# A change to a kernel

A Trainium2 kernel in raw Bass. Each change is traced through the code before it is run; then its result is given, and at the end why.

## The inputs

From the reference program:

~~~python
kernel_name = 'mk_xattn_seq_d2_seqx_r4_21ef65'
~~~

The reference program's inputs, by name, type and shape:

~~~text
x: float32 [4, 512, 320]
ctx_2048: float32 [4, 1024, 512]
fside_S_0: float32 [512]
L0_xattn_W_q: float32 [320, 320]
L0_xattn_W_k: float32 [512, 320]
L0_xattn_W_v: float32 [512, 320]
L0_xattn_W_k_ip: float32 [512, 320]
L0_xattn_W_v_ip: float32 [512, 320]
L0_xattn_W_out: float32 [320, 320]
L0_xattn_b_out: float32 [320]
L1_xattn_Wq: float32 [320, 320]
L1_xattn_Wk: float32 [320, 512]
L1_xattn_Wv: float32 [320, 512]
L1_xattn_Wk_ip: float32 [320, 512]
L1_xattn_Wv_ip: float32 [320, 512]
L1_xattn_Wo: float32 [320, 320]
L1_xattn_bo: float32 [320]
~~~

## The kernel

This version passes the check below. Parts that the changes do not touch are left out, as marked.

~~~python
import math
from collections import Counter, deque
from contextlib import ExitStack
import concourse.bass as bass
from concourse import mybir
ALU = mybir.AluOpType
ACT = mybir.ActivationFunctionType
F32 = mybir.dt.float32
F32R = mybir.dt.float32r
BF16 = mybir.dt.bfloat16
AX_X = mybir.AxisListType.X
P = 128
HEADS = 20
GROUP = 2
RING = 5
EPS = 1e-12
LOWEST = -3.0e38
SEM_SCALE = 0.5
LAG_UNITS = 124
WINDOW = 4
PRODUCTS = 6
IP, TEXT1 = 4, 77
KEY_EDGE = (IP, TEXT1)
Q_RUNS = ((0, 3, 0), (3, 5, 1), (5, 6, 2))
K_RUNS = ((0, 3), (3, 5), (5, 6))
VH = 22
VCOLS = 2 * VH
SEG = 256
V_SLOTS = 2
V1 = 33
CTX_COL = 17
SUM_COL = (16, 32)
P_SLOTS = 4
E_SLOTS = 3
SPACING = 2
BACKLOG = 5
MAX_SPAN = {"lead": (8, 4), "woven": (12, 9), "tail": (8, 14)}
ROWS_BEHIND = {"lead": 1, "woven": 3, "tail": 6}
BATCHES, PARTS = 4, 2
B, SQ, D, E, T = BATCHES * PARTS, 512 // PARTS, 320, 512, 1024
DH = D // HEADS
SCALE = float(DH) ** -0.5
NM = -(-D // P)
NE = E // P
NT = T // P
ST = SQ // P
HS = HEADS * ST
NG = HEADS // GROUP
MW = [min(P, D - P * m) for m in range(NM)]
UNITS = [(layer, b) for layer in range(2) for b in range(B)]
UNIT_KEYS = 2
NU = NT // UNIT_KEYS
PER_GROUP = GROUP * NU
# ... lines 54 to 56 left out
    def add(layer, i):
        k, r = divmod(i, PER_GROUP)
        x = (layer * B + k // NG, k % NG)
        if x not in number:
            number[x] = len(groups)
            groups.append(x)
        units.append((number[x], x[0], x[1] * GROUP + r // NU, r % NU))
# ... lines 64 to 70 left out
    def __init__(self, count):
        self.count = count
class Order:
    def __init__(self):
        self.steps, self.count, self.nth = [], Counter(), {}
        self.job, self.bank, self.bank_turn, self.before = {}, {}, {}, {}
        self.banks = deque(["spare", "score1", "av0", "acc0", "acc1", "acc2", "acc3"])
        self.latest_job = dict.fromkeys(self.banks, -1)
        self.note = {}
    def add(self, *step):
        self.steps.append(step)
        self.nth[step] = self.count[step[0]]
        self.count[step[0]] += 1
    def open_job(self, *key):
        self.banks.rotate(-1)
        bank = self.banks[0]
        self.job[key] = len(self.job)
        self.bank[key] = bank
        self.before[key] = self.latest_job[bank]
        self.latest_job[bank] = self.job[key]
        return self.job[key]
def plan():
# ... lines 93 to 106 left out
    def window_of(n):
        return max(w for w, at in enumerate(windows) if at <= n)
    def phase(n):
        return "lead" if n < woven else "woven" if n < tail else "tail"
    now = [0]
    later, urgent, topq, bgq, current = deque(), deque(), deque(), deque(), []
    done = dict(part=[0, 0], splits=0, vst=0, xout=[0] * NM, ctx=-1, x_in=-1, wo=-1, w=-1)
    pieces, slot_no = deque(), [0]
    def put_off(*steps):
        for step in steps:
            pieces.append((slot_no[0] + 2, step))
    def drain():
        while pieces:
            o.add(*pieces.popleft()[1])
    def settle():
        while later:
            later.popleft()[1]()
# ... lines 124 to 128 left out
        def first():
            o.add("split_hi", u, m, key, i)
        later.append((now[0] + 1, first))
        def lower():
            o.add("lower", u, m, key, i)
            done["part"][i % 2] += 1
            o.note[{"edge": "k"}.get(key[0], key[0]) + "_split", u, m] = tuple(done["part"])
        later.append((now[0] + (2 if phase(now[0]) == "lead" else 3), lower))
    def project_q(u):
        def w_loads():
            o.add("wq_loads", u)
        def w_split():
            o.note["wq_split", u] = done["x_in"]
            o.add("wq_split", u)
            put_off(*[("wq_split_lo", u, i) for i in range(2)])
        def x_loads():
            o.note["x_loads", u] = tuple(done["xout"])
            o.add("x_loads", u)
        def x_split():
            o.note["x_split", u] = done["x_in"]
            o.add("x_split", u)
            put_off(*[("x_split_lo", u, i) for i in range(2)])
        def q_task(m):
            def go():
                drain()
                job = o.open_job("q", u, m)
                for k in range(NM):
                    o.add("q", u, m, k)
                    if k < NM - 1:
                        yield
                done["x_in"] = job
                split(u, m, ("q", u, m))
            return go
# ... lines 162 to 164 left out
        first, second = close(u - B)
        return [w_loads] + first + [w_split] + second + [lambda: None, x_split, Pause(1)] + q
    def project_kv(u):
        layer = UNITS[u][0]
        def loads():
            o.note["kv_loads", u] = max(done["w"], done["ctx"])
            o.add("kv_loads", u)
        tasks = [loads, Pause(3)]
        def k_task(m, half):
            def go():
                job = o.open_job("k", u, m, half)
                for k in range(NE):
                    o.add("k", u, m, half, k)
                    if k < NE - 1:
                        yield
                done["w"] = done["ctx"] = job
                split(u, m, ("k", u, m, half))
            return go
        def edge_task(m):
            def go():
                job = o.open_job("edge", u, m)
                for k in range(NE):
                    o.add("edge", u, m, k)
                    if k < NE - 1:
                        yield
                done["w"] = done["ctx"] = job
                split(u, m, ("edge", u, m))
            return go
        for m in range(NM):
            edge = [(NE, edge_task(m))] if UNITS[u][1] == 0 else []
            tasks += [(NE, k_task(m, 0))] + edge + [(NE, k_task(m, 1))]
        def ip_norm():
            o.open_job("ip_norm", u)
            o.add("ip_norm", u)
        def ip_values():
            done["w"] = done["ctx"] = o.open_job("ip_values", u)
            o.add("ip_values", u)
        def ip_scale():
            o.note["ip_scale", u] = done["w"]
            o.add("ip_scale", u)
        def v_loads():
            o.note["v_loads", u] = done["w"]
            o.add("v_loads", u)
        tasks += [v_loads, Pause(2)]
        if layer == 0:
            tasks += [ip_norm, ip_values, ip_scale]
        def v_task(blk):
            def go():
                job = o.open_job("v", u, blk)
                for k in range(NE):
                    if k == NE - 1:
                        drain()
                    o.add("v", u, blk, k)
                    if k < NE - 1:
                        yield
                put_off(("v_hi", u, blk), ("v_rest", u, blk))
                done["w"] = done["ctx"] = job
                done["vst"] += 1
                o.note["v_done", u] = done["vst"]
            return go
        tasks += [(NE, v_task(blk)) for blk in range(NT if layer == 0 else NT + 1)]
        return tasks
    def load_qk(g):
        o.add("load_qk", g)
    def load_v(g):
        drain()
        o.add("load_v", g)
    def maxima(g):
        def half_task(j, st, half):
            def go():
                o.open_job("max", g, j, st, half)
                o.add("max", g, j, st, half)
            return go
        def rows_task():
            if ("neg_parts", g) not in o.nth:
                settle()
            o.open_job("max_rows", g)
            o.add("max_rows", g)
            rows_done.add(g)
        def neg_task():
            o.add("neg", g)
            later.append((now[0] + 1, lambda: o.add("neg_parts", g)))
            if g < 1:
                rows_task()
            else:
                urgent.append((min(now[0] + ROWS_BEHIND[phase(start_of[g])], max(now[0] + 1, start_of[g] - 5)), rows_task))
        return [half_task(j, st, half) for j in range(GROUP) for st in range(ST) for half in range(2)] + [neg_task]
    def close(u):
        layer, b = UNITS[u]
        def fuse():
            drain()
            o.add("fuse_root", u)
        def fuse_exp(i):
            def go():
                o.add("fuse_exp", u, i)
            return go
        def fuse_probs(i):
            def go():
                o.add("fuse_probs", u, i)
            return go
        def idle():
            pass
        fusing = [fuse, idle] + [fuse_exp(i) for i in range(4)] + [idle] + [fuse_probs(i) for i in range(3)]
        def probs_rows():
            o.open_job("probs_rows", u)
            o.add("probs_rows", u)
        def w_loads():
            o.add("wo_loads", u)
        def w_split():
            drain()
            o.note["wo_split", u] = done["wo"]
            o.add("wo_split", u)
            put_off(*[("wo_split_lo", u, i) for i in range(2)])
        tasks = [w_split]
        if layer == 0:
            tasks.append(probs_rows)
        def turn(m):
            def go():
                o.open_job("turn", u, m)
                steps = ST + 1 if layer == 0 else 1
                for k in range(steps):
                    o.add("turn", u, m, k)
                    if k < steps - 1:
                        yield
            return go
        def residual(m):
            o.add("residual", u, m)
        tasks += [lambda m=m: residual(m) for m in range(NM)]
        tasks += [(ST + 1 if layer == 0 else 1, turn(m)) for m in range(NM)]
        def finish(m):
            def go():
                drain()
                job = o.open_job("finish", u, m)
                for k in range(NM):
                    o.add("finish", u, m, k)
                    if k < NM - 1:
                        yield
                done["wo"] = job
                done["xout"][m] += 1
            return go
        tasks += [(NM, finish(m)) for m in range(NM)]
        return [w_loads] + (fusing if layer == 0 else []) + [Pause(1)], tasks
# ... lines 307 to 322 left out
    def run_all(*tasks):
        bgq.extend(tasks)
        while topq or bgq or current:
            run_step()
    def steps_of(tasks):
        return sum(t[0] if isinstance(t, tuple) else 1 for t in tasks if not isinstance(t, Pause))
# ... lines 329 to 335 left out
        layer = UNITS[u][0]
# ... lines 337 to 343 left out
    def due_of(u):
        return window_of(loads_from[place[(u, 0)]]) - (u < 2 * B - 1)
    def turn_head(u, h):
        if h == 0:
            drain()
        o.open_job("turn_head", u, h)
        o.add("turn_head", u, h)
    wq_loads, x_loads, _, wq_split, x_split, _, *first_q = project_q(0)
    kv_loads, _, *first_kv = project_kv(0)
    first_k, first_v_loads, first_v = first_kv[:3 * NM], first_kv[3 * NM], first_kv[3 * NM + 2:]
# ... lines 354 to 356 left out
    wq_split()
    x_split()
    kv_loads()
    o.add("row_scr")
    first_v_loads()
    o.add("constants")
    run_all(first_q[0], *first_k[0:3])
    settle()
    o.add("constant_parts")
    load_qk(0)
    load_qk(1)
    for c in range(2):
        o.add("fetch", 0, c)
    run_all(*first_v[0:4])
    rest, top, c = first_v[4:], maxima(0), 0
    while rest or top:
        drain()
        o.add("tokens", 0, c)
# ... lines 375 to 378 left out
        rest, top = rest[1:], top[2:] if c > 1 else top
    drain()
    o.add("tokens", 0, c)
    settle()
    drain()
    load_v(0)
    jobs, under_way = [], {}
    def add_job(tasks, deadline, side="q"):
        jobs.append([deadline, deque(tasks), side, 0])
    def unit_done(u):
        layer, b = UNITS[u]
# ... lines 390 to 398 left out
        else:
            first, second = close(u)
            add_job(first + second, window_of(start_of[place[(u, 0)]] + 16 * PER_GROUP * NG // PER_GROUP) if b + 2 < B else len(windows))
    def last_group(deadline, tasks):
        return deadline - sum(t.count for t in tasks if isinstance(t, Pause))
    def job_tasks(g):
        weight = [{"lead": 16, "woven": 20, "tail": 4}[phase(n)] for n in windows]
        total, rate = 0, 0
        for d, tasks, _, ready in sorted(jobs, key=lambda x: x[0]):
# ... lines 408 to 431 left out
        first = window_of(loads_from.get(m * P // (GROUP * DH), 0))
# ... lines 433 to 447 left out
        tasks = maxima(g)
# ... lines 449 to 452 left out
    def score_to(n):
        while scored[0] < min(n, len(chunks) - 1):
            scored[0] += 1
            g = chunks[scored[0]][0]
            while g not in rows_done:
                if not (current or topq or bgq or urgent and urgent[0][0] <= now[0]):
                    forced.append((now[0], g))
                    urgent[0] = (now[0], urgent[0][1])
                run_step()
            o.add("score", scored[0])
    def low_to(n):
        while lowered[0] < min(n, scored[0]):
            lowered[0] += 1
            o.add("low", lowered[0])
    def rows_of(n):
        _, u, h, c = chunks[n]
        if n < 0 or UNITS[u][0] == 0 or c < NU - 1:
            return
        o.add("l1_rows", n)
        urgent.append((n + 3, lambda: turn_head(u, h)))
        if h == HEADS - 1:
            urgent.append((n + 3, lambda: unit_done(u)))
# ... lines 475 to 516 left out
        now[0] = n
        layer, b = UNITS[u]
# ... lines 519 to 600 left out
def cross_attention_pair(nc, a, out):
    o, seq, chunks, tail = plan()
    nth, job, bank_of, before, note = o.nth, o.job, o.bank, o.before, o.note
# ... lines 604 to 632 left out
    with ctx:
        def sb(name, shape, dt=F32):
            return ctx.enter_context(nc.sbuf_tensor(name, shape, dt))
        def psum(name):
            return ctx.enter_context(nc.psum_tensor(name, [P, 512], F32))
        def sem(name):
            return ctx.enter_context(nc.semaphore(name))
        def scratch(name, shape, dt):
            return nc.dram_tensor(name, shape, dt, kind="Internal").ap()
        q_scr = scratch("q_scr", (2 * B, D, 6, SQ), BF16)
        k_scr = scratch("k_scr", (2 * BATCHES, D, 6, T), BF16)
# ... lines 644 to 657 left out
        w_text = sb("w_text", [P, NE, D + IP])
        w_ip = sb("w_ip", [P, NE, D])
# ... lines 660 to 662 left out
        ctx_t = sb("ctx_t", [P, NE, T])
        tok_stage = sb("tok_stage", [P, 2, E])
        tok_v = sb("tok_v", [P, NT, 2, SEG + 2 * VCOLS], F32R)
# ... lines 666 to 674 left out
        MR = GROUP * ST
# ... lines 676 to 688 left out
        part_bf = sb("part_bf", [P, 2, 3, 512], BF16)
        v_f = sb("v_f", [P, 2, D + IP])
        v_stage = sb("v_stage", [P, 2, HEADS, VCOLS], F32R)
# ... lines 692 to 694 left out
        ip_sq = sb("ip_sq", [P, NE, IP])
        ip_n = sb("ip_n", [P, 2, IP])
        ip_rep = sb("ip_rep", [P, NE, HEADS, IP])
# ... lines 698 to 701 left out
        FUSED, TURNED = HS * IP, NM * SQ
# ... lines 703 to 705 left out
        acc_all = ctx.enter_context(nc.psum_tensor("acc", [P, 4, 512], F32))
# ... lines 707 to 714 left out
        s_mem = sem("memsets_done")
        s_x = sem("x_loaded")
        s_wq = sem("wq_loaded")
        s_wk = sem("wk_loaded")
        s_ctx = sem("ctx_loaded")
        s_edge = sem("edge_ctx_loaded")
        s_wv = sem("wv_loaded")
        s_wo = sem("wo_loaded")
# ... lines 723 to 728 left out
        s_v0 = [sem(f"v_beside_tokens_loaded{i}") for i in range(2)]
# ... lines 730 to 732 left out
        s_part = [sem(f"part_stored{i}") for i in range(2)]
# ... lines 734 to 739 left out
        s_bg = sem("job_in_psum")
# ... lines 741 to 753 left out
        s_v1 = sem("v_hi_done")
        s_v2 = sem("v_ones_done")
        s_v3 = sem("v_lo_done")
# ... lines 757 to 765 left out
        s_ipsq = sem("ip_squares_done")
        s_ipsc = sem("ip_scale_steps")
        s_iprep = sem("ip_rep_done")
        x_nth = {s[1]: i for i, s in enumerate([s for s in o.steps if s[0] == "x_split"])}
        unit_nth = {s[1]: i for i, s in enumerate([s for s in o.steps if s[0] == "x_loads"])}
        wq_nth = {s[1]: i for i, s in enumerate([s for s in o.steps if s[0] == "wq_loads"])}
        wo_nth = {s[1]: i for i, s in enumerate([s for s in o.steps if s[0] == "wo_loads"])}
        turn_nth = {s[1:3]: i for i, s in enumerate([s for s in o.steps if s[0] == "turn" and s[3] == (ST if UNITS[s[1]][0] == 0 else 0)])}
        kv_unit_nth = {s[1]: i for i, s in enumerate([s for s in o.steps if s[0] == "kv_loads"])}
# ... lines 775 to 787 left out
        v_nth = {key: i for i, key in enumerate([key for key in job if key[0] == "v"])}
# ... lines 789 to 811 left out
        def columns_of(key):
            if key[0] == "q":
                return 0, SQ
            layer = UNITS[key[1]][0]
            if key[0] == "edge":
                return 0, B // PARTS * KEY_EDGE[layer]
            return (TEXT1 if layer and key[3] == 0 else 0), (512 - IP if layer == 0 and key[3] else 512)
        part_sums, part_waits = [[0], [0]], {}
        for s in [s for s in o.steps if s[0] == "lower"]:
            part_waits[s[4]] = part_sums[s[4] % 2][-1]
            part_sums[s[4] % 2].append(part_sums[s[4] % 2][-1] + 16 * (3 * B // PARTS if s[3][0] == "edge" else 3))
        key_weights, key_sum = {}, 0
        for u in kv_unit_nth:
            key_sum += 32 if UNITS[u][1] == 0 else 16
            key_weights[u] = key_sum
        edge_nth = {u: i for i, u in enumerate(u for u in kv_unit_nth if UNITS[u][1] == 0)}
        edge_ctx = [ctx_ip_edge[:], heads_out[1].rearrange("p s h v -> p (s h v)")[:, 0:NE * (B // PARTS) * TEXT1].rearrange("p (c n) -> p c n", c=NE)]
        def v_weights(u):
            return (first_v_text, first_v_ip) if u == 0 else (w_text, w_ip)
        def kv_unit(u):
            return u - UNITS[u][1] % PARTS
        def batch_of(u):
            return UNITS[u][1] // PARTS
        def queries_of(u):
            at = SQ * (UNITS[u][1] % PARTS)
            return slice(at, at + SQ)
        COMBINED = (4, 8)
        LOW_SPLITS = {"wq_split_lo": "wq_split", "x_split_lo": "x_split", "wo_split_lo": "wo_split"}
        SPLITS = {"wq_split": ("wq", w_q_raw, w_q, wq_nth), "x_split": ("x", x_raw, x_in, x_nth), "wo_split": ("wo", w_o_raw, w_o, wo_nth)}
        LOADED = {"wq": s_wq, "x": s_x, "wo": s_wo}
        def rows_of_chunks(x):
            return [x[:, 0:NM - 1, :], x[0:MW[NM - 1], NM - 1, :]]
        def ring_of(g):
            return g % RING
# ... lines 846 to 850 left out
        free_before_load, v_free, v_turn = {}, {}, {}
# ... lines 852 to 858 left out
        def bc(v, n):
            return v.rearrange("p (x o) -> p x o", o=1).broadcast_to([P, v.shape[1], n])
        block = ctx.enter_context(nc.Block())
        @block.tensor
        def _(e):
            def bank_free(*key):
                name = bank_of[key]
                if before[key] >= 0:
                    e.wait_ge(*out_of_psum[before[key]])
                if name in ("acc2", "acc3") and heads_passed:
                    e.wait_ge(s_sq, ST * heads_passed)
                return bank[name]
            heads_passed = 0
            for s in o.steps:
# ... lines 873 to 890 left out
                elif kind == "mix":
# ... lines 892 to 904 left out
                    if s2 == 0 and h == 0 and b % PARTS == 0:
                        e.wait_ge(s_toklo, NT * (b // PARTS) + c + 1)
                    if first:
                        turn = ST * heads0[n] + s2
                        if turn >= 2:
                            e.wait_ge(s_sq, turn - 1)
                        for i in (2 * s2, 2 * s2 + 1):
                            if note["head", n][f"acc{i}"] >= 0 and h % GROUP == 0:
                                e.wait_ge(*out_of_psum[note["head", n][f"acc{i}"]])
                        if s2 == 0:
                            e.wait_ge(s_v0[seg], 32 * (v_turn[g] // 2 + 1))
                    if not last:
                        e.matmul(out_a[:, 0:SEG + VCOLS], p_hi, tok_v[0:kk, c, seg, v_lo:v_lo + SEG + VCOLS], start=first, stop=False)
                        e.matmul(out_b[:, t0:t0 + SEG], p_hi, tok_v[0:kk, c, 1 - seg, VCOLS:VCOLS + SEG], start=first, stop=False)
# ... lines 919 to 969 left out
                elif kind == "max_rows":
                    g = s[1]
                    layer = UNITS[seq[g][0]][0]
                    n_rows = 96 + 3 * (layer + 1)
                    e.wait_ge(s_neg, nth["neg_parts", g] + 1)
                    if nth[s] == 0:
                        e.wait_ge(s_mem, 9)
                    bg = bank_free(*s)
                    for r in range(MR):
                        mm = e.matmul(bg[0:n_rows, r * P:(r + 1) * P], row_parts[:, layer, r, 0:n_rows], ident_bf[:], start=True, stop=True)
                    mm.then_inc(s_bg, 1)
                elif kind == "q":
                    _, u, m, k = s
# ... lines 983 to 991 left out
                    if k == NM - 1:
                        mm.then_inc(s_bg, 1)
                elif kind == "k":
                    _, u, m, half, k = s
                    layer, w, t0 = UNITS[u][0], MW[m], 512 * half
                    key = ("k", u, m, half)
                    lo, hi = columns_of(key)
                    if k == 0:
                        if m == 0 and half == 0:
                            e.wait_ge(s_ctx, 16 * (kv_unit_nth[u] + 1))
                            e.wait_ge(s_wk, key_weights[u])
                        bank_free(*key)
                    mm = e.matmul(bank[bank_of[key]][0:w, lo:hi], (w_ip if layer else w_text)[:, k, P * m:P * m + w], ctx_t[:, k, t0 + lo:t0 + hi],
                                  start=(k == 0), stop=(k == NE - 1))
                    if k == NE - 1:
                        mm.then_inc(s_bg, 1)
                elif kind == "edge":
                    _, u, m, k = s
                    layer, w = UNITS[u][0], MW[m]
                    key = ("edge", u, m)
                    lo, hi = columns_of(key)
                    if k == 0:
                        e.wait_ge(s_edge, 16 * (B // PARTS) * (edge_nth[u] + 1))
                        bank_free(*key)
                    mm = e.matmul(bank[bank_of[key]][0:w, lo:hi], (w_text if layer else w_ip)[:, k, P * m:P * m + w], edge_ctx[layer][:, k, :],
                                  start=(k == 0), stop=(k == NE - 1))
                    if k == NE - 1:
                        mm.then_inc(s_bg, 1)
                elif kind == "ip_norm":
                    u = s[1]
                    e.wait_ge(s_ipsq, ip_nth[u] + 1)
                    e.wait_ge(s_mem, 3)
                    bg = bank_free(*s)
                    for k in range(NE):
                        mm = e.matmul(bg[:, 0:IP], ones[:], ip_sq[:, k, :], start=(k == 0), stop=(k == NE - 1))
                    mm.then_inc(s_bg, 1)
                elif kind == "ip_values":
                    u = s[1]
                    e.wait_ge(s_iprep, ip_nth[u] + 1)
                    e.wait_ge(s_wv, 32 * (v_unit_nth[u] + 1))
                    bg = bank_free(*s)
                    for k in range(NE):
                        mm = e.matmul(bg[0:HEADS * IP, 0:D], ip_rep[:, k, :, :].rearrange("p h n -> p (h n)"),
                                      v_weights(u)[1][:, k, :], start=(k == 0), stop=(k == NE - 1))
                    mm.then_inc(s_bg, 1)
                elif kind == "v":
                    _, u, blk, k = s
# ... lines 1039 to 1108 left out
        def _(e):
            sq_count = 0
            for s in o.steps:
# ... lines 1112 to 1143 left out
                elif kind in SPLITS:
# ... lines 1145 to 1151 left out
                    if note[s] >= 0:
                        e.wait_ge(s_bg, note[s] + 1)
                    for h, f in zip(rows_of_chunks(hi), rows_of_chunks(raw)):
                        e.activation(h, f, ACT.Copy).then_inc(s_hi[name], 1)
                elif kind == "max_rows":
                    g = s[1]
                    layer, slot = UNITS[seq[g][0]][0], ring_of(g)
                    rows = slice(96, 96 + 3 * (layer + 1))
                    e.wait_ge(s_bg, job[s] + 1)
                    e.activation(q_ring[rows, slot, :, :].rearrange("p j t -> p (j t)"), bank[bank_of[s]][rows, :], ACT.Copy).then_inc(s_rows, 1)
                elif kind == "tokens":
                    _, b, c = s
                    e.wait_ge(s_tok[c % 2], 16 * (NT // 2 * b + c // 2 + 1))
                    if b:
                        e.wait_ge(s_main, tok_last[b - 1, c] + 1)
                    e.activation(tok_v[:, c, :, VCOLS:VCOLS + SEG], tok_stage[:, c % 2, :].rearrange("p (x y) -> p x y", x=2),
                                 ACT.Copy).then_inc(s_tokhi, 1)
                elif kind == "l1_rows":
                    n = s[1]
                    g, u, h, c = chunks[n]
                    e.wait_ge(s_main, n + 1)
                    if s in out_side_free:
                        e.wait_ge(s_bg, out_side_free[s] + 1)
                    e.activation(out_rows[0:2 * V1, h % 2, :], bank[out_name[u, h]][0:2 * V1, 0:SQ], ACT.Copy).then_inc(s_out, 1)
                elif kind == "ip_norm":
                    u = s[1]
# ... lines 1178 to 1187 left out
        def _(e):
            for s in o.steps:
# ... lines 1190 to 1203 left out
                elif kind == "constant_parts":
                    e.wait_ge(s_const, 64)
                    e.tensor_scalar(text_rows[:], ip_rows[:], -1.0, 1.0, ALU.mult, ALU.add).then_inc(s_mem, 1)
                    e.tensor_copy(ident_bf[:], ident[:]).then_inc(s_mem, 1)
                elif kind == "low":
# ... lines 1209 to 1214 left out
                elif kind == "split":
                    _, u, m, key, i = s
                    w, (lo, hi) = MW[m], columns_of(key)
                    f = part_f[0:w, i % 2, lo:hi]
                    e.wait_ge(s_bg, job[key] + 1)
                    if i >= 2:
                        e.wait_ge(s_part[i % 2], part_waits[i])
                    e.tensor_copy(f, bank[bank_of[key]][0:w, lo:hi]).then_inc(s_free, 1)
                elif kind == "split_hi":
                    _, u, m, key, i = s
                    w, (lo, hi) = MW[m], columns_of(key)
                    e.wait_ge(*out_of_psum[job[key]])
                    e.tensor_copy(part_bf[0:w, i % 2, 0, lo:hi], part_f[0:w, i % 2, lo:hi]).then_inc(s_h0, 1)
                elif kind == "lower":
                    _, u, m, key, i = s
                    w, (lo, hi) = MW[m], columns_of(key)
                    e.wait_ge(s_r, i + 1)
                    e.tensor_copy(part_bf[0:w, i % 2, 1, lo:hi], part_r[0:w, i % 2, lo:hi]).then_inc(s_h1, 1)
                elif kind == "ip_norm":
                    u = s[1]
                    ip_cols = ctx_t[:, :, T - IP:T]
                    e.wait_ge(s_ctx, 16 * (kv_unit_nth[u] + 1))
                    e.tensor_tensor(ip_sq[:], ip_cols, ip_cols, ALU.mult).then_inc(s_ipsq, 1)
                    e.wait_ge(s_bg, job[s] + 1)
                    e.tensor_copy(ip_n[:, 0, :], bank[bank_of[s]][:, 0:IP]).then_inc(s_free, 1)
                elif kind == "ip_scale":
# ... lines 1241 to 1244 left out
                    e.wait_ge(s_ipsc, i0 + 1)
                    e.reciprocal(ip_n[:, 1, :], ip_n[:, 0, :]).then_inc(s_ipsc, 1)
                    e.wait_ge(s_ipsc, i0 + 2)
                    e.wait_ge(s_bg, note[s] + 1)
                    e.tensor_tensor(v_weights(u)[0][:, :, D:D + IP], ctx_t[:, :, T - IP:T],
                                    ip_n[:, 1:2, :].broadcast_to([P, NE, IP]), ALU.mult).then_inc(s_ipsc, 1)
                elif kind == "ip_values":
                    u = s[1]
                    ip_cols = ctx_t[:, :, T - IP:T]
                    e.tensor_copy(ip_rep[:], ip_cols.rearrange("p c (o n) -> p c o n", o=1).broadcast_to([P, NE, HEADS, IP])).then_inc(s_iprep, 1)
                    e.wait_ge(s_bg, job[s] + 1)
                    if ip_nth[u] == 0:
                        e.wait_ge(s_const, 64)
                    e.tensor_tensor(v_block[:, batch_of(u) % 2, :], bank[bank_of[s]][0:HEADS * IP, 0:D], head_block[:], ALU.mult).then_inc(s_free, 1)
                elif kind == "v" and s[3] == NE - 1:
                    _, u, blk, _ = s
# ... lines 1261 to 1266 left out
                    one = ones_col if layer == 0 or 0 < blk < NT else (ip_rows if blk == 0 else text_rows)
                    e.wait_ge(s_bg, job[key] + 1)
                    if i >= 2:
                        e.wait_ge(s_vout[i % 2], 16 * (i // 2))
                    if i == 0:
                        e.wait_ge(s_const, 64)
                        e.wait_ge(s_mem, 6)
                    e.tensor_scalar(f[:, 0:n], bank[bank_of[key]][0:w, 0:n], one[0:w, 0:1], None, ALU.mult).then_inc(s_free, 1)
                elif kind == "v_hi":
                    _, u, blk = s
# ... lines 1277 to 1280 left out
                    if UNITS[u][0] == 1:
                        e.tensor_copy(v_stage[:, i % 2, :, 0:DH], f[:, 0:D].rearrange("p (h d) -> p h d", d=DH)).then_inc(s_v1, 1)
                    else:
                        v4 = v_pairs[:, i % 2]
                        e.tensor_copy(v4[:, :, 1:3, 0:DH], f[:, 0:D].rearrange("p (x j d) -> p x j d", j=2, d=DH)).then_inc(s_v1, 1)
                        ctx_ip = f[:, D:D + IP].rearrange("p (a b n) -> p a b n", a=1, b=1).broadcast_to([P, HEADS // 2, 2, IP])
                        e.tensor_copy(v4[:, :, 1:3, CTX_COL:CTX_COL + IP], ctx_ip).then_inc(s_vc, 1)
                elif kind == "v_rest":
# ... lines 1289 to 1292 left out
                    if UNITS[u][0] == 1:
                        e.tensor_copy(v_stage[:, i % 2, :, 2 * DH:2 * DH + 1],
                                      one[:, 0:1].rearrange("p (a b) -> p a b", a=1).broadcast_to([P, HEADS, 1])).then_inc(s_v2, 1)
                    else:
                        v4, v4f = v_pairs[:, i % 2], v_pairs.bitcast(F32)[:, i % 2]
# ... lines 1298 to 1514 left out
        def _(e):
            for s in o.steps:
# ... lines 1517 to 1548 left out
                elif kind == "kv_loads":
                    u = s[1]
                    layer = UNITS[u][0]
                    if note[s] >= 0:
                        e.wait_ge(s_bg, note[s] + 1)
                    first = UNITS[u][1] == 0
                    if layer == 0 or first:
                        e.dma_start(w_text[:, :, 0:D], a[f"wk{layer}"].rearrange("(c p) n -> p c n", p=P)).then_inc(s_wk, 16)
                    e.dma_start(ctx_t[:], a["ctxT"][batch_of(u)].rearrange("(c p) t -> p c t", p=P)).then_inc(s_ctx, 16)
                    if layer == 1 or first:
                        e.dma_start(w_ip[:], a[f"wkip{layer}"].rearrange("(c p) n -> p c n", p=P)).then_inc(s_wk, 16)
                    if first:
                        n = KEY_EDGE[layer]
                        t0 = 0 if layer else T - IP
                        for batch in range(B // PARTS):
                            e.dma_start(edge_ctx[layer][:, :, n * batch:n * batch + n],
                                        a["ctxT"][batch, :, t0:t0 + n].rearrange("(c p) t -> p c t", p=P)).then_inc(s_edge, 16)
                elif kind == "v_loads":
                    u = s[1]
                    layer = UNITS[u][0]
# ... lines 1569 to 1571 left out
                    else:
                        e.wait_ge(s_bg, note[s] + 1)
                    e.dma_start(v_text[:, :, 0:D], a[f"wv{layer}"].rearrange("(c p) n -> p c n", p=P)).then_inc(s_wv, 16)
                    e.dma_start(v_ip[:, :, :], a[f"wvip{layer}"].rearrange("(c p) n -> p c n", p=P)).then_inc(s_wv, 16)
                elif kind == "lower":
# ... lines 1577 to 1580 left out
                    if key[0] == "q":
                        for lo, hi, j in Q_RUNS:
                            e.dma_start(q_scr[u, rows, lo:hi, :],
                                        part_bf[0:w, i % 2, j:j + 1, 0:SQ].broadcast_to([w, hi - lo, SQ])).then_inc(s_part[i % 2], 16)
                    elif key[0] == "k":
                        c0, c1 = columns_of(key)
                        for lo, hi in K_RUNS:
                            e.dma_start(k_scr[u // PARTS, rows, lo:hi, 512 * key[3] + c0:512 * key[3] + c1],
                                        part_bf[0:w, i % 2, 0:hi - lo, c0:c1]).then_inc(s_part[i % 2], 16)
                    else:
                        n = KEY_EDGE[UNITS[u][0]]
                        t0 = 0 if UNITS[u][0] else T - IP
                        for batch in range(B // PARTS):
                            for lo, hi in K_RUNS:
                                e.dma_start(k_scr[u // PARTS + batch, rows, lo:hi, t0:t0 + n],
                                            part_bf[0:w, i % 2, 0:hi - lo, n * batch:n * batch + n]).then_inc(s_part[i % 2], 16)
                elif kind == "v_rest":
                    _, u, blk = s
                    i = v_nth["v", u, blk]
                    at = blk if UNITS[u][0] == 0 or blk == 0 else (1 if blk == NT else blk + 1)
                    cols = VCOLS if UNITS[u][0] == 0 else V1
                    e.wait_ge(s_v2, i + 1)
                    e.wait_ge(s_v3, i + 1)
                    e.dma_start(v_scr[u // PARTS, at, :, :].rearrange("p (h v) -> p h v", v=VCOLS)[:, :, 0:cols],
                                v_stage.bitcast(F32)[:, i % 2, :, 0:cols]).then_inc(s_vout[i % 2], 16)
                elif kind == "load_qk":
                    g = s[1]
# ... lines 1608 to 1610 left out
                    for i in range(2):
                        e.wait_ge(s_part[i], part_sums[i][max(q_done[i], k_done[i])])
                    if free_before_load[g]:
                        e.wait_ge(s_exp, free_before_load[g])
# ... lines 1615 to 1617 left out
                    e.dma_start(k_ring[96:102, slot, :, :],
                                row_scr[:, layer, :].rearrange("p (o t) -> p o t", o=1).broadcast_to([6, GROUP, T])).then_inc(s_qk[slot], 16)
                    e.dma_start(k_ring[0:96, slot, :, :],
                                k_scr[u // PARTS, at, :, :].rearrange("(h d) i t -> (d i) h t", d=DH)).then_inc(s_qk[slot], 16)
                    e.dma_start(q_ring[0:96, slot, :, :],
                                q_scr[u, at, :, :].rearrange("(h d) i t -> (d i) h t", d=DH)).then_inc(s_qk[slot], 16)
# ... lines 1624 to 1675 left out
def kernel(**inputs):
# ... lines 1677 to 1681 left out
    B, S, D = x.shape
    T = c.shape[1]
# ... lines 1684 to 1704 left out
    aps = {k: nc.dram_tensor(f"in_{k}", v.shape, F32, kind="ExternalInput").ap() for k, v in arrays.items()}
    out = nc.dram_tensor("out_T", (B, D, S), F32, kind="ExternalOutput").ap()
# ... lines 1707 to 1710 left out
~~~

## The check

Each version is built for the chip and then run in the instruction-level simulator with its race detector on. The run must end, and the outputs must be finite and agree with the reference within bounds. A version can fail by a data race, a semaphore race, a deadlock, NaN or inf, wrong values, a read of memory that it has not written, or a refusal by the build. The simulator fills memory that was never written with NaN and refuses most reads of bytes that still belong to an earlier tile. The race detector takes semaphore waits and drains, with what follows from them, as order. Queue order serves between TensorE's matmuls and transposes, except in the row-tile case below; on another engine it does not order a compute instruction's write after an earlier compute instruction's read, whatever the distance. It also counts as data races, when nothing orders them, two engines on one PSUM bank and 32-partition quadrant, reads included; two matmuls from different row tiles of one tiling mode into one bank and quadrant; and two Pool instructions in which different Q7 cores both read or both write the same 16 partitions, the cores being counted from each operand's start partition. A wait on an engine's compute instruction covers its earlier compute instructions. Most reads of SBUF or PSUM bytes last written under another tensor's name are refused, padding included.

## Change 1, to the kernel above

~~~diff
--- before.py
+++ after.py
@@ -169,6 +169,8 @@
         def loads():
             o.note["kv_loads", u] = max(done["w"], done["ctx"])
             o.add("kv_loads", u)
+            if u == B:
+                o.add("edge_loads", u)
         tasks = [loads, Pause(3)]
         def k_task(m, half):
             def go():
@@ -193,6 +195,8 @@
         for m in range(NM):
             edge = [(NE, edge_task(m))] if UNITS[u][1] == 0 else []
             tasks += [(NE, k_task(m, 0))] + edge + [(NE, k_task(m, 1))]
+        def ip_squares():
+            o.add("ip_squares", u)
         def ip_norm():
             o.open_job("ip_norm", u)
             o.add("ip_norm", u)
@@ -207,7 +211,7 @@
             o.add("v_loads", u)
         tasks += [v_loads, Pause(2)]
         if layer == 0:
-            tasks += [ip_norm, ip_values, ip_scale]
+            tasks += [ip_squares, ip_norm, ip_values, ip_scale]
         def v_task(blk):
             def go():
                 job = o.open_job("v", u, blk)
@@ -217,7 +221,7 @@
                     o.add("v", u, blk, k)
                     if k < NE - 1:
                         yield
-                put_off(("v_hi", u, blk), ("v_rest", u, blk))
+                put_off(("v_hi", u, blk), ("v_rest", u, blk), *([("v_first", blk)] if u == 0 else []))
                 done["w"] = done["ctx"] = job
                 done["vst"] += 1
                 o.note["v_done", u] = done["vst"]
@@ -243,10 +247,11 @@
             rows_done.add(g)
         def neg_task():
             o.add("neg", g)
-            later.append((now[0] + 1, lambda: o.add("neg_parts", g)))
             if g < 1:
-                rows_task()
+                o.add("neg_parts", g)
+                urgent.append((1, rows_task))
             else:
+                later.append((now[0] + 1, lambda: o.add("neg_parts", g)))
                 urgent.append((min(now[0] + ROWS_BEHIND[phase(start_of[g])], max(now[0] + 1, start_of[g] - 5)), rows_task))
         return [half_task(j, st, half) for j in range(GROUP) for st in range(ST) for half in range(2)] + [neg_task]
     def close(u):
@@ -357,18 +362,20 @@
     wq_split()
     x_split()
     kv_loads()
+    first_v_loads()
+    o.add("edge_loads", 0)
     o.add("row_scr")
-    first_v_loads()
     o.add("constants")
-    run_all(first_q[0], *first_k[0:3])
+    ip_squares, ip_norm, ip_values, ip_scale, *first_v = first_v
+    run_all(first_q[0], ip_squares, first_k[0], ip_norm, first_k[2], ip_scale, first_k[1], ip_values)
     settle()
     o.add("constant_parts")
     load_qk(0)
     load_qk(1)
     for c in range(2):
         o.add("fetch", 0, c)
-    run_all(*first_v[0:4])
-    rest, top, c = first_v[4:], maxima(0), 0
+    run_all(first_v[0])
+    rest, top, c = first_v[1:], maxima(0), 0
     while rest or top:
         drain()
         o.add("tokens", 0, c)
@@ -381,7 +388,6 @@
     o.add("tokens", 0, c)
     settle()
     drain()
-    load_v(0)
     jobs, under_way = [], {}
     def add_job(tasks, deadline, side="q"):
         jobs.append([deadline, deque(tasks), side, 0])
@@ -766,6 +772,7 @@
         s_ipsq = sem("ip_squares_done")
         s_ipsc = sem("ip_scale_steps")
         s_iprep = sem("ip_rep_done")
+        s_first_v = sem("first_values_copied")
         x_nth = {s[1]: i for i, s in enumerate([s for s in o.steps if s[0] == "x_split"])}
         unit_nth = {s[1]: i for i, s in enumerate([s for s in o.steps if s[0] == "x_loads"])}
         wq_nth = {s[1]: i for i, s in enumerate([s for s in o.steps if s[0] == "wq_loads"])}
@@ -819,7 +826,7 @@
         part_sums, part_waits = [[0], [0]], {}
         for s in [s for s in o.steps if s[0] == "lower"]:
             part_waits[s[4]] = part_sums[s[4] % 2][-1]
-            part_sums[s[4] % 2].append(part_sums[s[4] % 2][-1] + 16 * (3 * B // PARTS if s[3][0] == "edge" else 3))
+            part_sums[s[4] % 2].append(part_sums[s[4] % 2][-1] + 16 * (6 if s[3][0] == "edge" else 3))
         key_weights, key_sum = {}, 0
         for u in kv_unit_nth:
             key_sum += 32 if UNITS[u][1] == 0 else 16
@@ -912,7 +919,10 @@
                             if note["head", n][f"acc{i}"] >= 0 and h % GROUP == 0:
                                 e.wait_ge(*out_of_psum[note["head", n][f"acc{i}"]])
                         if s2 == 0:
-                            e.wait_ge(s_v0[seg], 32 * (v_turn[g] // 2 + 1))
+                            if v_turn[g]:
+                                e.wait_ge(s_v0[seg], 32 * (v_turn[g] // 2 + seg))
+                            else:
+                                e.wait_ge(s_first_v, 2 * NT)
                     if not last:
                         e.matmul(out_a[:, 0:SEG + VCOLS], p_hi, tok_v[0:kk, c, seg, v_lo:v_lo + SEG + VCOLS], start=first, stop=False)
                         e.matmul(out_b[:, t0:t0 + SEG], p_hi, tok_v[0:kk, c, 1 - seg, VCOLS:VCOLS + SEG], start=first, stop=False)
@@ -997,9 +1007,10 @@
                     key = ("k", u, m, half)
                     lo, hi = columns_of(key)
                     if k == 0:
+                        if m == 0:
+                            e.wait_ge(s_ctx, 32 * kv_unit_nth[u] + 16 * (half + 1))
                         if m == 0 and half == 0:
-                            e.wait_ge(s_ctx, 16 * (kv_unit_nth[u] + 1))
-                            e.wait_ge(s_wk, key_weights[u])
+                            e.wait_ge(s_wk, key_weights[u] if u else 16)
                         bank_free(*key)
                     mm = e.matmul(bank[bank_of[key]][0:w, lo:hi], (w_ip if layer else w_text)[:, k, P * m:P * m + w], ctx_t[:, k, t0 + lo:t0 + hi],
                                   start=(k == 0), stop=(k == NE - 1))
@@ -1012,6 +1023,7 @@
                     lo, hi = columns_of(key)
                     if k == 0:
                         e.wait_ge(s_edge, 16 * (B // PARTS) * (edge_nth[u] + 1))
+                        e.wait_ge(s_wk, key_weights[u])
                         bank_free(*key)
                     mm = e.matmul(bank[bank_of[key]][0:w, lo:hi], (w_text if layer else w_ip)[:, k, P * m:P * m + w], edge_ctx[layer][:, k, :],
                                   start=(k == 0), stop=(k == NE - 1))
@@ -1166,6 +1178,14 @@
                         e.wait_ge(s_main, tok_last[b - 1, c] + 1)
                     e.activation(tok_v[:, c, :, VCOLS:VCOLS + SEG], tok_stage[:, c % 2, :].rearrange("p (x y) -> p x y", x=2),
                                  ACT.Copy).then_inc(s_tokhi, 1)
+                elif kind == "v_first":
+                    i = v_nth["v", 0, s[1]]
+                    e.wait_ge(s_v1, i + 1)
+                    e.wait_ge(s_v2, i + 1)
+                    e.wait_ge(s_v3, i + 1)
+                    for j in range(GROUP):
+                        at = j * (VCOLS + SEG)
+                        e.activation(tok_v[:, s[1], 0, at:at + VCOLS], v_stage.bitcast(F32)[:, i % 2, j, :], ACT.Copy).then_inc(s_first_v, 1)
                 elif kind == "l1_rows":
                     n = s[1]
                     g, u, h, c = chunks[n]
@@ -1230,11 +1250,14 @@
                     w, (lo, hi) = MW[m], columns_of(key)
                     e.wait_ge(s_r, i + 1)
                     e.tensor_copy(part_bf[0:w, i % 2, 1, lo:hi], part_r[0:w, i % 2, lo:hi]).then_inc(s_h1, 1)
+                elif kind == "ip_squares":
+                    u = s[1]
+                    ip_cols = ctx_t[:, :, T - IP:T]
+                    e.wait_ge(s_ctx, 32 * (kv_unit_nth[u] + 1))
+                    e.tensor_tensor(ip_sq[:], ip_cols, ip_cols, ALU.mult).then_inc(s_ipsq, 1)
+                    e.tensor_copy(ip_rep[:], ip_cols.rearrange("p c (o n) -> p c o n", o=1).broadcast_to([P, NE, HEADS, IP])).then_inc(s_iprep, 1)
                 elif kind == "ip_norm":
                     u = s[1]
-                    ip_cols = ctx_t[:, :, T - IP:T]
-                    e.wait_ge(s_ctx, 16 * (kv_unit_nth[u] + 1))
-                    e.tensor_tensor(ip_sq[:], ip_cols, ip_cols, ALU.mult).then_inc(s_ipsq, 1)
                     e.wait_ge(s_bg, job[s] + 1)
                     e.tensor_copy(ip_n[:, 0, :], bank[bank_of[s]][:, 0:IP]).then_inc(s_free, 1)
                 elif kind == "ip_scale":
@@ -1245,13 +1268,12 @@
                     e.wait_ge(s_ipsc, i0 + 1)
                     e.reciprocal(ip_n[:, 1, :], ip_n[:, 0, :]).then_inc(s_ipsc, 1)
                     e.wait_ge(s_ipsc, i0 + 2)
-                    e.wait_ge(s_bg, note[s] + 1)
+                    if u:
+                        e.wait_ge(s_bg, note[s] + 1)
                     e.tensor_tensor(v_weights(u)[0][:, :, D:D + IP], ctx_t[:, :, T - IP:T],
                                     ip_n[:, 1:2, :].broadcast_to([P, NE, IP]), ALU.mult).then_inc(s_ipsc, 1)
                 elif kind == "ip_values":
                     u = s[1]
-                    ip_cols = ctx_t[:, :, T - IP:T]
-                    e.tensor_copy(ip_rep[:], ip_cols.rearrange("p c (o n) -> p c o n", o=1).broadcast_to([P, NE, HEADS, IP])).then_inc(s_iprep, 1)
                     e.wait_ge(s_bg, job[s] + 1)
                     if ip_nth[u] == 0:
                         e.wait_ge(s_const, 64)
@@ -1268,6 +1290,8 @@
                     e.wait_ge(s_bg, job[key] + 1)
                     if i >= 2:
                         e.wait_ge(s_vout[i % 2], 16 * (i // 2))
+                    if 2 <= i < NT + 2:
+                        e.wait_ge(s_first_v, 2 * (i - 1))
                     if i == 0:
                         e.wait_ge(s_const, 64)
                         e.wait_ge(s_mem, 6)
@@ -1554,15 +1578,18 @@
                     first = UNITS[u][1] == 0
                     if layer == 0 or first:
                         e.dma_start(w_text[:, :, 0:D], a[f"wk{layer}"].rearrange("(c p) n -> p c n", p=P)).then_inc(s_wk, 16)
-                    e.dma_start(ctx_t[:], a["ctxT"][batch_of(u)].rearrange("(c p) t -> p c t", p=P)).then_inc(s_ctx, 16)
+                    ctx_of = a["ctxT"][batch_of(u)].rearrange("(c p) t -> p c t", p=P)
+                    for half in range(2):
+                        e.dma_start(ctx_t[:, :, 512 * half:512 * half + 512], ctx_of[:, :, 512 * half:512 * half + 512]).then_inc(s_ctx, 16)
                     if layer == 1 or first:
                         e.dma_start(w_ip[:], a[f"wkip{layer}"].rearrange("(c p) n -> p c n", p=P)).then_inc(s_wk, 16)
-                    if first:
-                        n = KEY_EDGE[layer]
-                        t0 = 0 if layer else T - IP
-                        for batch in range(B // PARTS):
-                            e.dma_start(edge_ctx[layer][:, :, n * batch:n * batch + n],
-                                        a["ctxT"][batch, :, t0:t0 + n].rearrange("(c p) t -> p c t", p=P)).then_inc(s_edge, 16)
+                elif kind == "edge_loads":
+                    layer = UNITS[s[1]][0]
+                    n = KEY_EDGE[layer]
+                    t0 = 0 if layer else T - IP
+                    for batch in range(B // PARTS):
+                        e.dma_start(edge_ctx[layer][:, :, n * batch:n * batch + n],
+                                    a["ctxT"][batch, :, t0:t0 + n].rearrange("(c p) t -> p c t", p=P)).then_inc(s_edge, 16)
                 elif kind == "v_loads":
                     u = s[1]
                     layer = UNITS[u][0]
@@ -1590,10 +1617,10 @@
                     else:
                         n = KEY_EDGE[UNITS[u][0]]
                         t0 = 0 if UNITS[u][0] else T - IP
-                        for batch in range(B // PARTS):
-                            for lo, hi in K_RUNS:
-                                e.dma_start(k_scr[u // PARTS + batch, rows, lo:hi, t0:t0 + n],
-                                            part_bf[0:w, i % 2, 0:hi - lo, n * batch:n * batch + n]).then_inc(s_part[i % 2], 16)
+                        for lo, hi in K_RUNS:
+                            for j in range(lo, hi):
+                                e.dma_start(k_scr[u // PARTS:u // PARTS + B // PARTS, rows, j, t0:t0 + n].rearrange("b r t -> r b t"),
+                                            part_bf[0:w, i % 2, j - lo, 0:n * (B // PARTS)].rearrange("p (b t) -> p b t", t=n)).then_inc(s_part[i % 2], 16)
                 elif kind == "v_rest":
                     _, u, blk = s
                     i = v_nth["v", u, blk]
~~~

### Trace

1. Hunks, in order.
- `loads` adds `edge_loads` for u == B; `edge_loads` for u = 0 is added by hand after `first_v_loads()`.
- New step `ip_squares` takes over the writes of `ip_sq` and `ip_rep`.
- `v_first` is put off behind `v_rest` for unit 0.
- In `neg_task`, group 0 adds `neg_parts` at once and makes `rows_task` urgent.
- The prologue is reordered: q0, squares, k(0,0), norm, k(0,1), scale, edge(0), values. `load_v(0)` is removed.
- New semaphore `s_first_v`. `part_sums` counts 6 DMAs per edge.
- PE waits change on `s_v0`/`s_first_v`, `s_ctx`, `s_wk`, and `s_wk` again for the edge.
- ACT gets `v_first`, writing `tok_v[:, blk, 0, ...]`. The vector engine gets `ip_squares`, a conditional wait in `ip_scale`, and an `s_first_v` wait.
- The `ctx_t` load is split into two DMAs on one `s_ctx`. The edge loads move. The edge stores are reshaped.

2. Edge stores. `K_RUNS` gives (0,3), (3,5), (5,6), so j runs over 3 + 2 + 1 = 6 DMAs and 96 increments, which matches `16 * (6 if ...)`. The destination is `k_scr[0:4]` for u = 0 and `k_scr[4:8]` for u = 8, out of 8. It becomes (w, 4, n), and the source `part_bf[0:w, i % 2, j - lo, 0:4n]` is also (w, 4, n). For n = 77 that is 308 of 512 columns. Plane j - lo matches the old `0:hi - lo`. Values and counts agree.

3. Edge loads. The total of `s_edge` is still 4·16 per layer, and PE waits for 64·(edge_nth + 1), a full total. For u = B the step follows `kv_loads` on the same issuing program, after that step's `s_bg` wait, so the guard on `heads_out[1]` is not moved. For u = 0 nothing earlier is printed as using `ctx_ip_edge`.

4. Prologue unpacking. After `kv_loads, _`, there are nine key tasks, then `v_loads`, a Pause, then four ip steps and the v tasks. `ip_squares, ip_norm, ip_values, ip_scale, *first_v` fits. `run_all(first_v[0])` runs v0 and `first_v[1:]` leaves seven, as many as before. The split indices become q0 = 0, k(0,0) = 1, k(0,1) = 2, edge = 3. The last `k_split` note for m = 0 comes from the edge and holds (2, 2), so `load_qk` still covers both k halves.

5. `ip_squares` overwrites `ip_sq` and `ip_rep`. Could the previous unit's matmuls still read them? It waits `s_ctx` for 32·(nth + 1), the total of both halves. That load was issued only after `s_bg` passed the last v job of the previous unit, and PE matmuls complete in order. Closed. `ip_norm` waits `s_ipsq` and `ip_values` waits `s_iprep`, each incremented once per unit. In `ip_scale` for u = 0 the dropped wait guarded earlier readers of columns D:D+IP; the first v matmul on them comes later. Its sum does not depend on that wait.

6. `v_first`, blk 0: i = 0, waits `s_v1`, `s_v2`, `s_v3` ≥ 1. The `s_vc` copy is earlier on the vector queue than `v_rest`, so the wait on `s_v2` covers it. Columns are 0:44 and 300:344 of 344, within bounds. Reuse of `v_stage`: i = 2 waits `s_first_v` ≥ 2 (blk 0 done), i = 5 waits 8, i = 9 waits 16 = 2·NT. Could it deadlock? The `drain()` at the head of the `while rest or top` loop adds `v_first(0)` before v(1) runs, ahead of v(2)'s vector step, so ACT reaches it. Closed.

7. Value loads. With group 0 gone, turn 1 (seg 1) waits 32·(0+1) = 32, turn 2 (seg 0) 32·(1+0) = 32, turn 3 (seg 1) 64. That agrees with one load of 32 per turn from turn 1 on, provided `v_turn` still counts group 0 as 0; the lines filling `v_turn` are left out.

8. Group 0 rows: `neg_parts` is added right after `neg`, and `rows_task` finds it in `o.nth`. The `max_rows` matmul waits `s_neg` for it. The internals of `neg_parts` and of `run_step` are left out.

9. Now the context load. The issuer writes, with no wait between:
`w_text` → `s_wk` +16; `ctx_t[:, :, 0:512]` → `s_ctx` +16; `ctx_t[:, :, 512:1024]` → `s_ctx` +16; `w_ip` → `s_wk` +16.
PE at k(0,0) waits `s_ctx` ≥ 32·0 + 16·1 = 16, then reads columns 0:508 or so of the first half. Can only the first half's DMA supply those 16? By the Trainium skill's DMA page, each of up to 16 engines posts its own +1 when its share lands, completion is not FIFO per issuing engine, and two DMAs in flight on one semaphore can fill each other's count. Eight increments from half 0 and eight from half 1 satisfy the wait while half of the first transfer is outstanding. Nothing between the two `dma_start` calls orders them. The wait for half 1 is 32, a full total, and is sound, but the one for half 0 is not.

10. Do later units escape? For a unit with nth = 1 the wait at half 0 is 32 + 16 = 48, and increments 33 to 64 come from both halves again. The same fault recurs in every kv unit. The old line waited for the only DMA of the unit.

11. `s_wk` for unit 0: `e.wait_ge(s_wk, key_weights[u] if u else 16)` waits 16 of 32, while the `w_ip` DMA, issued with no wait after `w_text`, raises the same semaphore. A count of 16 may come partly from `w_ip` with `w_text` not fully landed. Before, the wait was 32. The added edge wait for 32 comes after k(0,0) and does not repair its read. The other multi-DMA semaphores keep to totals: `s_const` 64, `s_wv` 32, `s_edge` 64, and the slot pairs `s_part`, `s_vout` keep only one user's transfers in flight.

12. Weighing. The edge stores, `v_first` and the ip reorder trace clean on the printed lines. The hidden `v_turn` lines leave some doubt. The earliest and certain structural fault is the partial wait on semaphores shared by two unordered DMAs, met at the first k matmul for `s_ctx` (16 of 32) and `s_wk` (16 of 32). The unordered read of `ctx_t` or `w_text` is its consequence, yet the fault itself is a wait that different increments can meet. The forecast is a semaphore race reported at k(0, 0, half 0).

Verdict before the run: it fails with a semaphore race (chance of passing: 12 in 100).

### Result

The version failed with a semaphore race.

~~~text
SemaphoreRace: PE (I-64) waits for semaphore $108 ctx_loaded >= 16, which can be met by SP (I-53935) (incremented it to 16) and also by SP (I-53936) (incremented it to 32): on hardware the wait may pass after either.
~~~

## Trying a fix

Steps 9 to 11 found this: PE I-64 is the `k` wait for $108 `ctx_loaded` >= 16, and SP I-53935 and I-53936 are the unordered half loads. A repair needs one count per half, and likewise per weight on `s_wk` for unit 0.

~~~diff
--- before.py
+++ after.py
@@ -723,5 +723,7 @@
         s_wq = sem("wq_loaded")
         s_wk = sem("wk_loaded")
+        s_wk_edge = sem("first_edge_weights_loaded")
         s_ctx = sem("ctx_loaded")
+        s_ctx1 = sem("ctx_second_half_loaded")
         s_edge = sem("edge_ctx_loaded")
         s_wv = sem("wv_loaded")
@@ -830,5 +832,5 @@
         key_weights, key_sum = {}, 0
         for u in kv_unit_nth:
-            key_sum += 32 if UNITS[u][1] == 0 else 16
+            key_sum += 32 if u == B else 16
             key_weights[u] = key_sum
         edge_nth = {u: i for i, u in enumerate(u for u in kv_unit_nth if UNITS[u][1] == 0)}
@@ -1009,7 +1011,7 @@
                     if k == 0:
                         if m == 0:
-                            e.wait_ge(s_ctx, 32 * kv_unit_nth[u] + 16 * (half + 1))
+                            e.wait_ge((s_ctx, s_ctx1)[half], 16 * (kv_unit_nth[u] + 1))
                         if m == 0 and half == 0:
-                            e.wait_ge(s_wk, key_weights[u] if u else 16)
+                            e.wait_ge(s_wk, key_weights[u])
                         bank_free(*key)
                     mm = e.matmul(bank[bank_of[key]][0:w, lo:hi], (w_ip if layer else w_text)[:, k, P * m:P * m + w], ctx_t[:, k, t0 + lo:t0 + hi],
@@ -1024,5 +1026,5 @@
                     if k == 0:
                         e.wait_ge(s_edge, 16 * (B // PARTS) * (edge_nth[u] + 1))
-                        e.wait_ge(s_wk, key_weights[u])
+                        e.wait_ge(s_wk if u else s_wk_edge, key_weights[u])
                         bank_free(*key)
                     mm = e.matmul(bank[bank_of[key]][0:w, lo:hi], (w_text if layer else w_ip)[:, k, P * m:P * m + w], edge_ctx[layer][:, k, :],
@@ -1254,5 +1256,5 @@
                     u = s[1]
                     ip_cols = ctx_t[:, :, T - IP:T]
-                    e.wait_ge(s_ctx, 32 * (kv_unit_nth[u] + 1))
+                    e.wait_ge(s_ctx1, 16 * (kv_unit_nth[u] + 1))
                     e.tensor_tensor(ip_sq[:], ip_cols, ip_cols, ALU.mult).then_inc(s_ipsq, 1)
                     e.tensor_copy(ip_rep[:], ip_cols.rearrange("p c (o n) -> p c o n", o=1).broadcast_to([P, NE, HEADS, IP])).then_inc(s_iprep, 1)
@@ -1581,7 +1583,7 @@
                     ctx_of = a["ctxT"][batch_of(u)].rearrange("(c p) t -> p c t", p=P)
                     for half in range(2):
-                        e.dma_start(ctx_t[:, :, 512 * half:512 * half + 512], ctx_of[:, :, 512 * half:512 * half + 512]).then_inc(s_ctx, 16)
+                        e.dma_start(ctx_t[:, :, 512 * half:512 * half + 512], ctx_of[:, :, 512 * half:512 * half + 512]).then_inc((s_ctx, s_ctx1)[half], 16)
                     if layer == 1 or first:
-                        e.dma_start(w_ip[:], a[f"wkip{layer}"].rearrange("(c p) n -> p c n", p=P)).then_inc(s_wk, 16)
+                        e.dma_start(w_ip[:], a[f"wkip{layer}"].rearrange("(c p) n -> p c n", p=P)).then_inc(s_wk if u else s_wk_edge, 16)
                 elif kind == "edge_loads":
                     layer = UNITS[s[1]][0]
~~~

Each context half now raises its own semaphore once per unit, and `ip_squares` reads only the second half. `s_wk` reaches 16 from `w_text` alone in unit 0; later totals fall by 16 and unit B still waits for both. Reloads follow an `s_bg` wait, so they cannot fill earlier counts. Two more semaphores and left-out uses of the old counts are small risks. A fault in the new prologue or `v_first`, hidden so far, is the larger one. Chance of passing: 77 in 100.

The patched version passed the check.

The run confirms that the patched version builds, ends and agrees with the reference; it was not run on a chip. The patch cures the fault: the two context halves no longer share a count, and neither do unit 0's two key weights. It gives up no overlap the change made: the first half-0 matmul still need not wait for half 1 or `w_ip`. One count per load is not the only repair: a wait for the total of both loads would also be sound, but would give up that overlap. The `s_wk` hunks were not tested alone.

## Why change 1 failed

A count below the total of the DMAs in flight on a semaphore, with nothing ordering them, identifies none of them, because each engine posts its own +1 and completion order is not fixed. This rests on the Trainium skill's DMA page. A chip is exposed too: the same page reports stale data observed with a shared semaphore; this version was not run there. The earlier kernel had one context DMA per unit and waited for the totals of `s_wk`.

The trace in hindsight. The forecast was right. Step 9 decided it, with the true cause and pair. Step 9 is false in one detail: "reads columns 0:508 or so of the first half". `columns_of` gives 0 to 512 for half 0 in layer 0; the 508 bound belongs to half 1. The result settles that the partial wait on `ctx_loaded` is refused. The second fault named in step 11, a wait of 16 on `s_wk` shared by `w_text` and `w_ip`, is not in the message; the patched version removes it with `s_wk_edge`. Steps 7 and 8 rested on left-out lines (`v_turn`, `neg_parts`, `run_step`); the patched version leaves their printed lines unchanged, so its pass raises no objection there.

To carry over. When one load is split into several DMAs, or a wait is lowered below the total, check every DMA on that semaphore that the wait does not count: its increments are safe only if they are ordered after the wait, or after the increments that the wait counts. Among DMAs that nothing orders, a partial count identifies none.
